# A change to a kernel

A Trainium2 kernel in raw Bass. Each change is traced through the code before it is run; then its result is given, and at the end why.

## The inputs

From the reference program:

~~~python
kernel_name = 'mk_seq_postln_d1_jaxref_r8_92af12'
~~~

The reference program's inputs, by name, type and shape:

~~~text
L0_attn_x: float32 [8, 1024, 128]
L0_attn_gamma: float32 [128]
L0_attn_beta: float32 [128]
L0_attn_f_in_w: float32 [512, 128]
L0_attn_f_conv_w: float32 [256, 1, 4]
L0_attn_f_conv_b: float32 [256]
L0_attn_f_xproj_w: float32 [40, 256]
L0_attn_f_dt_w: float32 [256, 8]
L0_attn_f_dt_b: float32 [256]
L0_attn_f_A_log: float32 [256, 16]
L0_attn_f_D: float32 [256]
L0_attn_f_out_w: float32 [128, 256]
L0_attn_b_in_w: float32 [512, 128]
L0_attn_b_conv_w: float32 [256, 1, 4]
L0_attn_b_conv_b: float32 [256]
L0_attn_b_xproj_w: float32 [40, 256]
L0_attn_b_dt_w: float32 [256, 8]
L0_attn_b_dt_b: float32 [256]
L0_attn_b_A_log: float32 [256, 16]
L0_attn_b_D: float32 [256]
L0_attn_b_out_w: float32 [128, 256]
L0_ffn_Wg: float32 [128, 8]
L0_ffn_bg: float32 [8]
L0_ffn_W0: float32 [8, 128, 512]
L0_ffn_b0: float32 [8, 512]
L0_ffn_W1: float32 [8, 128, 512]
L0_ffn_b1: float32 [8, 512]
L0_ffn_W2: float32 [8, 512, 128]
L0_ffn_b2: float32 [8, 128]
~~~

## The kernel

This version passes the check below. Parts that the changes do not touch are left out, as marked.

~~~python
from contextlib import ExitStack
import concourse.bass as bass
import numpy as np
from concourse import mybir
F32 = mybir.dt.float32
BF16 = mybir.dt.bfloat16
ALU = mybir.AluOpType
ACT = mybir.ActivationFunctionType
AX_X = mybir.AxisListType.X
EXP_LN_TABLES = "natural_log_exp_and_others"
B, L, D = 8, 1024, 128
P = 128
DI = 2 * D
NH = DI // P
N = 16
TAPS = 4
R = 8
CH = 512
NC = L // CH
BLK = L // P
CB = CH // P
NSEG = 2 * NC
STEPS = NSEG * N
E = 8
HID = 512
HB = HID // P
UNITS = NC * E
# ... lines 28 to 40 stand in the diff
         12: ("comb", 0), 13: ("combT", 0), 14: ("b2", 0)}
# ... lines 42 to 73 stand in the diff
    if k in Z_SLOTS:
        s = Z_SLOTS[k]
        events.append(("z", 0 if s else 1, s, 0))
    if r == 0 and 0 <= u < UNITS:
        events.append(("gates", -1, u))
# ... lines 79 to 88 stand in the diff
def before(b, count):
    if isinstance(b, int):
        return sum(count(i) for i in range(-1, b))
    return before(1, count) + (b - 1) * count(1)
def tiles_of(b):
    return [e for e in events_of(b) if e[0] in SCRATCH_TILES]
def norms_of(b):
    return [e for e in events_of(b) if e[0] == "spread"]
def iterations(eng, do):
    do(-1)
    do(0)
    with eng.Fori(1, B - 1) as b:
        do(b)
    do(B - 1)
    do(B)
FFN = [("g", HB * e[2] + j) if e[0] == "gates" else ("h", e[2]) for e in ITERATION
       if e[0] in ("gates", "hidden") for j in range(HB if e[0] == "gates" else 1)]
FFN_AT = {t: i for i, t in enumerate(FFN)}
HG_SLOTS = 4
FFN_BANKS = 2
assert len(FFN) == 2 * SUBS
def build(nc, a, out):
    x_rows = a["x"].rearrange("b (c p) d -> b p c d", p=P)
    out_rows = out.rearrange("b (c p) d -> b p c d", p=P)
    with ExitStack() as ctx:
        def sb(name, shape, dt=F32):
            return ctx.enter_context(nc.sbuf_tensor(name, shape, dt))
        def psum(name, shape, dt=F32):
            return ctx.enter_context(nc.psum_tensor(name, shape, dt))
        def sem(name):
# ... lines 119 to 136 stand in the diff
        wg = sb("wg", [P, E])
        bg = sb("bg", [P, E])
        w0 = sb("w0", [P, E, HID])
# ... lines 140 to 143 left out
        b2 = sb("b2", [E, D])
        xn = sb("xn", [P, BLK, D])
        res = sb("res", [P, BLK, D])
        stats = sb("stats", [P, BLK, 6])
        mean = sb("mean", [P, BLK])
        apart = sb("apart", [P, BLK])
        rstd = sb("rstd", [P, BLK])
        var = sb("var", [P, BLK])
# ... lines 152 to 171 stand in the diff
        work = sb("work", [P, BLK, E])
        first = sb("first", [P, BLK, E])
        second = sb("second", [P, BLK, E])
# ... lines 175 to 177 left out
        vmax = sb("vmax", [P, BLK])
        gap = sb("gap", [P, BLK])
        ratio = sb("ratio", [P, BLK])
# ... lines 181 to 208 stand in the diff
            sem(n) for n in ("tile_ready", "g_ready", "hg_ready", "hg_used", "unit_added"))
        def wait(eng, s, value):
            if not (isinstance(value, int) and value <= 0):
                eng.wait_ge(s, value)
        def tile_count(b, tile):
            return before(b, lambda i: len(tiles_of(i))) + tiles_of(b).index(tile) + 1
        def tile_wait(eng, b, tile):
            wait(eng, scratch_ready, tile_count(b, tile))
        def left_wait(eng, b, tile):
            wait(eng, scratch_free, tile_count(b, tile))
        def last_count(b, k):
            s, n = divmod(k, N)
            d, c = divmod(s, NC)
            return b * 2 * (NC - 1) * N + (d * (NC - 1) + c) * N + n + 1
# ... lines 223 to 229 stand in the diff
            mamba_loads += [
# ... lines 231 to 246 stand in the diff
            (w2[:], a["W2"].rearrange("e (j p) d -> p e j d", p=P)),
            (b0[:], a["b0"]), (b1[:], a["b1"]),
            (b2[:], a["b2"]),
# ... lines 250 to 252 left out
        def _(sp):
            sp.sem_inc(stored, 16)
            sp.dma_start(xn[:], x_rows[0]).then_inc(x_loaded, 16)
            for dst, src in mamba_loads:
                sp.dma_start(dst, src).then_inc(mamba_loaded, 16)
            sp.dma_start(res[:], x_rows[0]).then_inc(res_loaded, 16)
# ... lines 259 to 312 stand in the diff
                if name == "xnT":
                    if i == 0:
                        pe.wait_ge(xn_ready, q + 1)
                    claim(b)
                    d, g = divmod(i, NC)
                    for j in range(CB):
                        r = g * CB + j
                        mm = pe.transpose(scratch[:, j * P:(j + 1) * P], xn[:, (BLK - 1 - r) if d else r, :],
                                          (flip if d else ident)[:])
                elif name == "u":
                    claim(b)
                    for t in range(TAPS):
                        mm = pe.matmul(scratch[:], in_u[:, d, t, i * P:(i + 1) * P],
# ... lines 326 to 361 stand in the diff
                    claim(b)
                    for j in range(CB):
                        mm = pe.transpose(scratch[:, j * P:(j + 1) * P], x1[:, i * CB + j, :], ident[:])
                elif name == "logits":
                    claim(b)
                    for j in range(BLK):
                        mm = pe.matmul(scratch[:, j * E:(j + 1) * E], x1T[:, j * P:(j + 1) * P], wg[:],
                                       start=True, stop=True)
                elif name == "combT":
# ... lines 371 to 373 left out
                    for j in range(CB):
                        mm = pe.matmul(scratch[0:E, j * P:(j + 1) * P], comb[:, i * CB + j, :], ident[:],
                                       start=True, stop=True)
                elif name == "b2":
                    claim(b)
                    for j in range(CB):
                        r = i * CB + j
                        mm = pe.matmul(scratch[:, j * D:(j + 1) * D], combT[:, r * P:(r + 1) * P], b2[:],
                                       start=True, stop=True)
                mm.then_inc(scratch_ready, 1)
            def ffn_tile(q, kind, sub):
                at = FFN_AT[(kind, sub)]
# ... lines 386 to 390 left out
                pe.matmul(ffn_in[:, at % FFN_BANKS, :], (w1 if kind == "g" else w0)[:, e, j * P:(j + 1) * P],
                          x1T[:, c * CH:(c + 1) * CH], start=True, stop=True).then_inc(tile_ready, 1)
            def down(q, sub):
                u, j = divmod(sub, HB)
                pe.wait_ge(hg_ready, q * SUBS + sub + 1)
                if j == 0 and u:
                    wait(pe, unit_added, q * UNITS + u)
                for i in range(CB):
                    mm = pe.matmul(ffn_out[:, i, :], hg[:, sub % HG_SLOTS, i * P:(i + 1) * P], w2[:, u % E, j, :],
                                   start=(j == 0 and i == 0), stop=(j == HB - 1), skip_group_check=True)
                mm.then_inc(hg_used, 1)
            def iteration(b):
                claimed.clear()
# ... lines 404 to 415 stand in the diff
                        for j in range(HB):
                            ffn_tile(b + off, "g", arg[0] * HB + j)
                    elif name == "hidden":
                        ffn_tile(b + off, "h", *arg)
                    elif name == "down":
# ... lines 421 to 445 stand in the diff
                act.activation(rstd[:], var[:], ACT.Ln).then_inc(log_ready, 1)
                act.wait_ge(log_ready, nth + 1)
                act.activation(rstd[:], rstd[:], ACT.Exp, scale=-0.5).then_inc(root_ready, 1)
            def gates(q, u):
                if u >= 2:
                    wait(act, hg_ready, q * SUBS + (u - 1) * HB)
                for j in range(HB):
                    at = FFN_AT[("g", u * HB + j)]
                    act.wait_ge(tile_ready, q * 2 * SUBS + at + 1)
                    act.activation(g_act[:, u % 2, j, :], ffn_in[:, at % FFN_BANKS, :], ACT.Silu,
                                   bias=b1[:, u % E, j:j + 1]).then_inc(g_ready, 1)
                if FFN_FROM + 3 * u not in Z_SLOTS:
                    exp_ln_tables()
# ... lines 459 to 489 stand in the diff
                        left_wait(act, b, event)
# ... lines 491 to 525 stand in the diff
                    elif name == "gates":
                        gates(b + off, *arg)
                    elif name in SCRATCH_TILES:
                        scratch_tile(b, b + off, event)
            act.wait_ge(mamba_loaded, 16 * len(mamba_loads))
            exp_ln_tables()
# ... lines 532 to 555 stand in the diff
            def links(b):
                return sum(LINKS.get(e[0], 0) for e in events_of(b))
            def link(b, ins):
                linked[0] += 1
                ins.then_inc(chain, 1)
                dve.wait_ge(chain, before(b, links) + linked[0])
            def spread_over(v):
                return v[:].rearrange("p (i o) -> p i o", o=1).to_broadcast([P, BLK, E])
            def stats_of(b, q, which):
# ... lines 565 to 571 stand in the diff
                    ins = dve.bn_stats(stats[:, i, :], (xn, res, x1)[which][:, i, :])
                ins.then_inc(stats_ready, 1)
            def spread(b, event):
# ... lines 575 to 582 left out
                dve.tensor_tensor(var[:], var[:], apart[:], ALU.add).then_inc(var_ready, 1)
            def normal(b, q, which, nth):
# ... lines 585 to 590 left out
                if which == 1:
                    dve.wait_ge(stored, 16 * (q + 1))
                for i in range(BLK):
                    ins = dve.tensor_scalar(dst[:, i, :], src[:, i, :], mean[:, i:i + 1], rstd[:, i:i + 1],
                                            ALU.subtract, ALU.mult)
# ... lines 596 to 627 stand in the diff
                dve.wait_ge(tile_ready, q * 2 * SUBS + at + 1)
                dve.wait_ge(g_ready, q * SUBS + sub + 1)
                if sub >= HG_SLOTS:
                    wait(dve, hg_used, q * SUBS + sub + 1 - HG_SLOTS)
                dve.scalar_tensor_tensor(hg[:, sub % HG_SLOTS, :], ffn_in[:, at % FFN_BANKS, :], b0[:, u % E, j:j + 1],
                                         g_act[:, u % 2, j, :], ALU.add, ALU.mult).then_inc(hg_ready, 1)
            def add_unit(b, q, u):
                c, e = divmod(u, E)
                dve.wait_ge(hg_used, q * SUBS + HB * (u + 1))
                if u:
                    wait(dve, unit_added, q * UNITS + u)
                else:
                    left_wait(dve, b, ("b2", -1, 0, 1))
                for i in range(CB):
                    r = c * CB + i
                    ins = dve.scalar_tensor_tensor(x1[:, r, :], ffn_out[:, i, :], comb[:, r, e:e + 1], x1[:, r, :],
                                                   ALU.mult, ALU.add)
                ins.then_inc(unit_added, 1)
# ... lines 646 to 652 left out
            def best_two(b):
                left_wait(dve, b, ("logits", -1, 0, 0))
# ... lines 655 to 659 left out
                dve.tensor_tensor(gap[:], m2[:], m1[:], ALU.subtract).then_inc(gap_ready, 1)
            def shares(b, q):
# ... lines 662 to 667 left out
                dve.tensor_tensor(comb[:], first[:], second[:], ALU.add).then_inc(comb_ready, 1)
            def scratch_rows(i):
                return scratch[:].rearrange("p (i e) -> p i e", i=i)
            def iteration(b):
# ... lines 672 to 674 left out
                for event in events_of(b):
# ... lines 676 to 680 left out
                        stats_of(b, q, arg[1])
                    elif name == "spread":
                        spread(b, event)
# ... lines 684 to 718 stand in the diff
                        shares(b, q)
                    elif name == "b2":
# ... lines 721 to 727 stand in the diff
                assert not isinstance(b, int) or linked[0] == links(b), (linked, links(b))
            dve.memset(xnT[:, :, 0:TAPS - 1], 0.0).then_inc(pad_ready, 1)
            dve.wait_ge(mamba_loaded, 16 * len(mamba_loads))
            for i in range(2):
                dve.tensor_tensor(in_u[:, i], taps(i).rearrange("p e t -> p t e"),
                                  in_w[:, i:i + 1, 0:DI].to_broadcast([P, TAPS, DI]), ALU.mult).then_inc(taps_ready, 1)
            iterations(dve, iteration)
def kernel(**inputs):
    import numpy as _np
    import concourse.bacc as _bacc
    from concourse import mybir as _mybir
    from concourse.bass_utils import run_bass_kernel_spmd as _run
# ... lines 740 to 756 left out
    rows = _np.arange(3 * BC)[:, None] % BC == _np.arange(BC)[None, :]
# ... lines 758 to 769 left out
~~~

## The check

Each version is built for the chip and then run in the instruction-level simulator with its race detector on. The run must end, and the outputs must be finite and agree with the reference within bounds. A version can fail by a data race, a semaphore race, a deadlock, NaN or inf, wrong values, a read of memory that it has not written, or a refusal by the build. The simulator fills memory that was never written with NaN and refuses most reads of bytes that still belong to an earlier tile.

## Change 1, to the kernel above

~~~diff
--- before.py
+++ after.py
@@ -28,13 +28,16 @@
 SUBS = UNITS * HB
 EPS = 1e-5
 NEG = -3.0e38
+DT_AT = 32
+XR = DT_AT + R
 BC = 2 * N
-XR = 3 * BC + R
+C_SLOTS = 4
+DIAGS = 3
 DIRS = ("f_", "b_")
-PREPARE = {0: ("u", 0), 1: ("u", 1), 8: ("xdbl", 0), 9: ("rest", 0),
-           10: ("dt", 0), 11: ("dt", 1), 12: ("low", 0), 13: ("dtu", 0)}
+PREPARE = {3: (("u", 0),), 4: (("u", 1),), 8: (("xdbl", 0), ("bT", 0)), 9: (("dt", 0),), 10: (("dt", 1),),
+           11: (("dtu", 0),), 12: (("dtuT", 0),), 13: (("dtuT", 1),)}
 Z_SLOTS = {6: 1, 23: 2, 38: 3, 53: 0}
-FINISH = {1: ("gate", 0), 2: ("turn", 0), 3: ("turn", 1), 4: ("out", 0), 5: ("residual", 0)}
+FINISH = {1: ("gate", 0), 3: ("out", 0), 4: ("flip", 0)}
 NEXT_NORM = {17: ("stats", 0), 18: ("spread", 0), 20: ("normal", 0), 29: ("xnT", 0), 30: ("xnT", 1),
              45: ("xnT", 2), 46: ("xnT", 3)}
 ROUTE = {6: ("stats", 1), 7: ("spread", 1), 8: ("normal", 1), 9: ("x1T", 0), 10: ("logits", 0), 11: ("best", 0),
@@ -42,32 +45,36 @@
 SECOND = ("x1T", "combT", "b2")
 OUT_NORM = {61: ("stats", 2), 62: ("spread", 2), 63: ("normal", 2)}
 FFN_FROM = 11
+SP_EVENTS = {2: ("store", -2), 12: ("res_load", 0), 52: ("xn_load", 2)}
 def slot_events(k):
     def at(step):
         return step // STEPS, step % STEPS
     seg, local = divmod(k, N)
     u, r = divmod(k - FFN_FROM, 3)
-    events = [("c_row", *at(k + 2)), ("decay", *at(k + 2))]
+    events = [("diag", *at(k + 2)), ("c_load", *at(k + 3)), ("decay", *at(k + 2)), ("drive", *at(k + 1), 0)]
     hidden = [("hidden", -1, u * HB + j) for j in ((), (0, 1), (2, 3))[r] if 0 <= u < UNITS]
     events += hidden
-    events += [("scan", 0, k), ("sum", *at(k - 2))]
+    events += [("scan", 0, k), ("product", 0, k), ("sum", *at(k - 2)), ("drive", *at(k + 1), 1)]
     tiles = []
     if local in FINISH:
         name, i = FINISH[local]
-        tiles.append((name, (seg - 1) // NSEG, (seg - 1) % NSEG, i))
-    if local in PREPARE:
-        name, i = PREPARE[local]
+        s = (seg - 1) % NSEG
+        if name != "flip" or s >= NC:
+            tiles.append((name, (seg - 1) // NSEG, s, i))
+    for name, i in PREPARE.get(local, ()):
         tiles.append((name, (seg + 1) // NSEG, (seg + 1) % NSEG, i))
-        if name == "dt" and i == 0:
-            tiles.append(("mid", (seg + 1) // NSEG, (seg + 1) % NSEG, 0))
+        if name == "xdbl":
+            tiles.append(("c_store", (seg + 1) // NSEG, (seg + 1) % NSEG, i))
     for table, off in ((NEXT_NORM, 1), (ROUTE, -1), (OUT_NORM, -1)):
         if k in table:
             tiles.append((table[k][0], off, 0, table[k][1]))
     events += tiles
+    if k in SP_EVENTS:
+        events.append(SP_EVENTS[k])
     for du, j in ((), ((-1, 2), (-1, 3)), ((0, 0), (0, 1)))[r]:
         if 0 <= u + du < UNITS:
             events.append(("down", -1, (u + du) * HB + j))
-    events += [("product",) + e[1:] for e in hidden]
+    events += [("hg",) + e[1:] for e in hidden]
     if r == 1 and 0 <= u - 1 < UNITS:
         events.append(("add", -1, u - 1))
     later = [(e[0], e[1], e[2], 1) for e in tiles if e[0] in SECOND]
@@ -79,10 +86,9 @@
     if k in Z_SLOTS:
         s = Z_SLOTS[k]
         later.append(("z", 0 if s else 1, s, 1))
-    events.append(("b_row", *at(k + 1)))
     return events + later
 ITERATION = [e for k in range(STEPS) for e in slot_events(k)]
-SCRATCH_TILES = ("u", "z", "xdbl", "dt", "turn", "out", "xnT", "x1T", "logits", "combT", "b2")
+SCRATCH_TILES = ("u", "z", "xdbl", "bT", "dt", "dtuT", "out", "flip", "xnT", "x1T", "logits", "combT", "b2")
 LINKS = {"spread": 2, "normal": 4, "stats": 0, "best": 12, "comb": 5}
 def events_of(b):
     return [e for e in ITERATION if not isinstance(b, int) or 0 <= b + e[1] < B]
@@ -119,18 +125,19 @@
             return ctx.enter_context(nc.semaphore(name))
         ident = sb("ident", [P, P])
         flip = sb("flip", [P, P])
-        pick = sb("pick", [3 * BC, BC], BF16)
         prio = sb("prio", [P, E])
         in_w = sb("in_w", [P, 2, 2 * DI])
         in_u = sb("in_u", [P, 2, TAPS, DI])
         conv_b = sb("conv_b", [P, 2, NH])
         xproj = sb("xproj", [P, 2, NH, XR])
+        b_proj = sb("b_proj", [P, 2, NH, N])
         dt_w = sb("dt_w", [XR, 2, DI])
         dt_b = sb("dt_b", [P, 2, NH])
         a_log = sb("a_log", [P, 2, NH, N])
         a_exp = sb("a_exp", [P, 2, NH, N])
         a_neg = sb("a_neg", [P, 2, NH, N])
         d_skip = sb("d_skip", [P, 2, NH])
+        d_diag = sb("d_diag", [P, 2, NH, P])
         out_w = sb("out_w", [P, 2, NH, D])
         gamma = sb("gamma", [P, 1])
         beta = sb("beta", [P, 1])
@@ -152,20 +159,18 @@
         newton = sb("newton", [P, BLK])
         xnT = sb("xnT", [P, 2, TAPS - 1 + L])
         uc = sb("uc", [P, NH, CH])
-        gate = sb("gate", [P, 2, CB, DI])
-        parts = sb("parts", [3 * BC, 2, CH], BF16)
-        rest = sb("rest", [P, CH])
-        dt_low = rest
-        mid = sb("mid", [3 * BC, CH], BF16)
+        gate = sb("gate", [P, 2, NH, CH])
+        x_rows_dt = sb("x_rows_dt", [XR, CH])
+        bT = sb("bT", [P, 2, CB, N])
+        diag = sb("diag", [P, DIAGS, CB, P])
+        rows = sb("rows", [P, CB, D])
         dt = sb("dt", [P, 2, NH, CH])
-        dtu = sb("dtu", [P, 2, NH, CH])
-        du = sb("du", [P, NH, CH])
+        dtu = sb("dtu", [P, NH, CH])
+        dtuT = sb("dtuT", [P, 2, CB, DI])
         decay = sb("decay", [P, 4, NH, CH])
-        c_rep = sb("c_rep", [P, 4, CH])
+        c_rep = sb("c_rep", [P, C_SLOTS, CH])
         state = sb("state", [P, 4, NH, CH])
         last = sb("last", [P, N, NH])
-        one = sb("one", [P, NH])
-        y_turn = du
         x1 = sb("x1", [P, BLK, D])
         x1T = sb("x1T", [P, L])
         logits = sb("logits", [P, BLK, E])
@@ -181,28 +186,27 @@
         wsum = sb("wsum", [P, BLK])
         weight1 = sb("weight1", [P, BLK])
         weight2 = sb("weight2", [P, BLK])
-        combT = uc[0:E].rearrange("e h t -> e (h t)")
+        combT = sb("combT", [E, L])
         g_act = sb("g_act", [P, 2, HB, CH])
         hg = sb("hg", [P, HG_SLOTS, CH])
-        b_rep = psum("b_rep", [P, CH])
-        drive = psum("drive", [P, CH])
+        drive = psum("drive", [P, NH, CH])
         scratch = psum("scratch", [P, CH])
-        y_acc = psum("y_acc", [P, CB, DI])
+        y_acc = psum("y_acc", [P, NH, CH])
         ffn_in = psum("ffn_in", [P, FFN_BANKS, CH])
         ffn_out = psum("ffn_out", [P, CB, D])
+        c_rows = nc.dram_tensor("c_rows", [2, N, CH], F32).ap()
         mamba_loaded, ffn_loaded = sem("mamba_loaded"), sem("ffn_loaded")
         x_loaded, res_loaded, rows_ready, stored = (sem(n) for n in ("x_loaded", "res_loaded", "rows_ready", "stored"))
-        a_ready, one_ready, pad_ready = sem("a_ready"), sem("one_ready"), sem("pad_ready")
+        a_ready, zero_ready, pad_ready = sem("a_ready"), sem("zero_ready"), sem("pad_ready")
         stats_ready, var_ready, log_ready, root_ready = sem("stats_ready"), sem("var_ready"), sem("log_ready"), sem("root_ready")
         scratch_ready, scratch_free, chain = sem("scratch_ready"), sem("scratch_free"), sem("chain")
         xn_ready, taps_ready, uc_ready = sem("xn_ready"), sem("taps_ready"), sem("uc_ready")
-        hi_ready, rest_ready, mid_ready, parts_ready = sem("hi_ready"), sem("rest_ready"), sem("mid_ready"), sem("parts_ready")
         exp_ready, soft_ready, dt_ready = sem("exp_ready"), sem("soft_ready"), sem("dt_ready")
-        dtu_ready, du_ready = sem("dtu_ready"), sem("du_ready")
-        b_ready, c_ready, c_copied = sem("b_ready"), sem("c_ready"), sem("c_copied")
+        dtu_ready, diag_ready = sem("dtu_ready"), sem("diag_ready")
+        c_stored = sem("c_stored")
+        c_loaded = [sem(f"c_loaded_{i}") for i in range(C_SLOTS)]
         decay_ready, drive_ready, scan_ready = sem("decay_ready"), sem("drive_ready"), sem("scan_ready")
-        summed_rows = sem("summed_rows")
-        last_ready, ch_ready, summed, gated = sem("last_ready"), sem("ch_ready"), sem("summed"), sem("gated")
+        last_ready, product_ready, summed, gated = sem("last_ready"), sem("product_ready"), sem("summed"), sem("gated")
         x1_ready, gap_ready, ratio_ready, comb_ready = (
             sem(n) for n in ("x1_ready", "gap_ready", "ratio_ready", "comb_ready"))
         tile_ready, g_ready, hg_ready, hg_used, unit_added = (
@@ -223,7 +227,7 @@
         def taps(i):
             return state[:, i].rearrange("p h t -> p (h t)").rearrange("p (e t) -> p e t", t=TAPS)
         mamba_loads = [
-            (ident[:], a["ident"]), (flip[:], a["flip"]), (pick[:], a["pick"]), (prio[:], a["prio"]),
+            (ident[:], a["ident"]), (flip[:], a["flip"]), (prio[:], a["prio"]),
             (gamma[:], a["gamma"].rearrange("(p o) -> p o", o=1)), (beta[:], a["beta"].rearrange("(p o) -> p o", o=1)),
         ]
         for i, d in enumerate(DIRS):
@@ -231,16 +235,15 @@
                 (in_w[:, i, :], a[d + "in_w"]),
                 (taps(i), a[d + "conv_w"].rearrange("(o e) t -> o e t", o=1).to_broadcast([P, DI, TAPS])),
                 (conv_b[:, i], a[d + "conv_b"]),
-                (dt_w[3 * BC:XR, i, :], a[d + "dt_w"]),
+                (dt_w[DT_AT:XR, i, :], a[d + "dt_w"]),
                 (dt_b[:, i], a[d + "dt_b"]),
                 (a_log[:, i], a[d + "A_log"].rearrange("(h p) n -> p h n", p=P)),
                 (d_skip[:, i], a[d + "D"]),
                 (out_w[:, i], a[d + "out_w"].rearrange("(h p) d -> p h d", p=P)),
-                (xproj[:, i, :, 3 * BC:XR], a[d + "xproj_w"][:, 0:R].rearrange("(h p) r -> p h r", p=P)),
+                (xproj[:, i, :, DT_AT:XR], a[d + "xproj_w"][:, 0:R].rearrange("(h p) r -> p h r", p=P)),
+                (xproj[:, i, :, 0:N], a[d + "xproj_w"][:, R + N:R + 2 * N].rearrange("(h p) r -> p h r", p=P)),
+                (b_proj[:, i], a[d + "xproj_w"][:, R:R + N].rearrange("(h p) r -> p h r", p=P)),
             ]
-            for c in range(3):
-                mamba_loads.append((xproj[:, i, :, c * BC:(c + 1) * BC],
-                                    a[d + "xproj_w"][:, R:R + BC].rearrange("(h p) r -> p h r", p=P)))
         ffn_loads = [
             (wg[:], a["Wg"]), (bg[:], a["bg"].rearrange("(o e) -> o e", o=1).to_broadcast([P, E])),
             (w0[:], a["W0"].rearrange("e d h -> d e h")), (w1[:], a["W1"].rearrange("e d h -> d e h")),
@@ -259,54 +262,61 @@
             for dst, src in ffn_loads:
                 sp.dma_start(dst, src).then_inc(ffn_loaded, 16)
             for b in range(-1, B + 1):
-                if 0 < b < B:
-                    sp.wait_ge(x1_ready, b)
-                    sp.dma_start(res[:], x_rows[b]).then_inc(res_loaded, 16)
-                if b + 2 < B:
-                    tile_wait(sp, b, ("xnT", 1, 0, 2 * NC - 1))
-                    sp.dma_start(xn[:], x_rows[b + 2]).then_inc(x_loaded, 16)
-                if b > 0:
-                    sp.wait_ge(rows_ready, b)
-                    sp.dma_start(out_rows[b - 1], x1[:]).then_inc(stored, 16)
+                for name, off, *arg in events_of(b):
+                    q = b + off
+                    if name == "c_store":
+                        s = arg[0]
+                        left_wait(sp, b, ("xdbl", off, s, 0))
+                        if q * NSEG + s >= 2:
+                            for i in range(C_SLOTS):
+                                sp.wait_ge(c_loaded[i], 16 * (N // C_SLOTS) * (q * NSEG + s - 1))
+                        sp.dma_start(c_rows[s % 2], x_rows_dt[0:N, :]).then_inc(c_stored, 16)
+                    elif name == "c_load":
+                        s, n = divmod(arg[0], N)
+                        if n == 0:
+                            sp.wait_ge(c_stored, 16 * (q * NSEG + s + 1))
+                        wait(sp, product_ready, q * STEPS + arg[0] - C_SLOTS + 1)
+                        sp.dma_start(c_rep[:, arg[0] % C_SLOTS, :],
+                                     c_rows[s % 2, n:n + 1, :].to_broadcast([P, CH])).then_inc(c_loaded[arg[0] % C_SLOTS], 16)
+                    elif name == "res_load" and b > 0:
+                        sp.wait_ge(x1_ready, b)
+                        sp.dma_start(res[:], x_rows[b]).then_inc(res_loaded, 16)
+                    elif name == "xn_load":
+                        tile_wait(sp, b, ("xnT", 1, 0, 2 * NC - 1))
+                        sp.dma_start(xn[:], x_rows[b + 2]).then_inc(x_loaded, 16)
+                    elif name == "store":
+                        sp.wait_ge(rows_ready, q + 1)
+                        sp.dma_start(out_rows[q], x1[:]).then_inc(stored, 16)
+            sp.wait_ge(rows_ready, B)
+            sp.dma_start(out_rows[B - 1], x1[:]).then_inc(stored, 16)
             sp.wait_ge(stored, 16 * (B + 1))
         @block.tensor
         def _(pe):
             claimed = []
-            def claim(b, c_step=None):
-                if not claimed or claimed[-1][0] == "C":
-                    ahead = c_step if c_step is not None else 0 if b < 0 else B * STEPS
-                    wait(pe, c_copied, claimed[-1][1] if claimed else ahead)
-                if not claimed or claimed[-1][0] != "C":
-                    mine = len([t for t in claimed if t[0] != "C"])
-                    wait(pe, scratch_free, before(b, lambda i: len(tiles_of(i))) + mine)
-                claimed.append(("tile",) if c_step is None else ("C", c_step + 1))
-            def b_row(q, k):
+            def claim(b):
+                wait(pe, scratch_free, before(b, lambda i: len(tiles_of(i))) + len(claimed))
+                claimed.append(b)
+            def drive_half(b, off, k, h):
+                q = b + off
                 s, n = divmod(k, N)
-                wait(pe, drive_ready, NH * (q * STEPS + k))
-                pe.matmul(b_rep[:], pick[:, n:n + 1].to_broadcast([3 * BC, P]), parts[:, s % 2, :], start=True, stop=True).then_inc(b_ready, 1)
-            def c_row(b, q, k):
-                s, n = divmod(k, N)
-                if n == 0:
-                    pe.wait_ge(parts_ready, q * NSEG + s + 1)
-                claim(b, q * STEPS + k)
-                pe.matmul(scratch[:], pick[:, N + n:N + n + 1].to_broadcast([3 * BC, P]), parts[:, s % 2, :],
-                          start=True, stop=True).then_inc(c_ready, 1)
-            def sum_states(b, q, k):
+                if n == 0 and h == 0:
+                    left_wait(pe, b, ("dtuT", off, s, 1))
+                if h == 0:
+                    pe.wait_ge(diag_ready, q * STEPS + k + 1)
+                wait(pe, scan_ready, NH * (q * STEPS + k - 1) + h + 1)
+                for i in range(CB):
+                    mm = pe.matmul(drive[:, h, i * P:(i + 1) * P], dtuT[:, s % 2, i, h * P:(h + 1) * P],
+                                   diag[:, k % DIAGS, i, :], start=True, stop=True)
+                mm.then_inc(drive_ready, 1)
+            def sum_states(q, k):
                 s, n = divmod(k, N)
                 if n == 0:
                     wait(pe, gated, q * NSEG + s)
-                    pe.wait_ge(du_ready, q * NSEG + s + 1)
-                    for i in range(CB):
-                        for h in range(NH):
-                            pe.matmul(y_acc[:, i, h * P:(h + 1) * P], du[:, h, i * P:(i + 1) * P], ident[:],
-                                      start=(i % 2 == 0 and h == 0), stop=False, is_transpose=True,
-                                      skip_group_check=True)
-                pe.wait_ge(ch_ready, q * STEPS + k + 1)
-                for i in range(CB):
                     for h in range(NH):
-                        mm = pe.matmul(y_acc[:, i, h * P:(h + 1) * P], state[:, k % 4, h, i * P:(i + 1) * P],
-                                       ident[:], start=False, stop=(n == N - 1), is_transpose=True,
-                                       skip_group_check=True)
+                        pe.matmul(y_acc[:, h, :], d_diag[:, s // NC, h, :], uc[:, h, :], start=True, stop=False)
+                pe.wait_ge(product_ready, q * STEPS + k + 1)
+                for h in range(NH):
+                    mm = pe.matmul(y_acc[:, h, :], ident[:], state[:, k % 4, h, :], start=False, stop=(n == N - 1))
                 mm.then_inc(summed, 1)
             def scratch_tile(b, q, name, s, i):
                 d, c = divmod(s, NC)
@@ -326,36 +336,45 @@
                                        xnT[:, d, c * CH + t:c * CH + t + CH], start=(t == 0), stop=(t == TAPS - 1))
                 elif name == "z":
                     claim(b)
-                    for j in range(2):
-                        t0 = TAPS - 1 + c * CH + (2 * i + j) * P
-                        mm = pe.matmul(scratch[:, j * DI:(j + 1) * DI], xnT[:, d, t0:t0 + P],
-                                       in_w[:, d, DI:2 * DI], start=True, stop=True)
+                    t0 = TAPS - 1 + c * CH
+                    mm = pe.matmul(scratch[:], in_w[:, d, DI + i * P:DI + (i + 1) * P], xnT[:, d, t0:t0 + CH],
+                                   start=True, stop=True)
                 elif name == "xdbl":
                     pe.wait_ge(uc_ready, q * NSEG + s + 1)
                     claim(b)
                     for h in range(NH):
                         mm = pe.matmul(scratch[0:XR, :], xproj[:, d, h, :], uc[:, h, :], start=(h == 0),
                                        stop=(h == NH - 1))
-                elif name == "dt":
-                    if i == 0:
-                        pe.wait_ge(hi_ready, q * NSEG + s + 1)
-                    claim(b)
-                    mm = pe.matmul(scratch[:], dt_w[3 * BC:XR, d, i * P:(i + 1) * P], dt_low[3 * BC:XR, :],
-                                   start=True, stop=True)
-                elif name == "turn":
-                    if i == 0:
-                        pe.wait_ge(gated, q * NSEG + s + 1)
-                    claim(b)
-                    for j in range(CB):
-                        at = CB - 1 - j if d else j
-                        mm = pe.transpose(scratch[:, at * P:(at + 1) * P],
-                                          gate[:, s % 2, j, i * P:(i + 1) * P], (flip if d else ident)[:])
-                elif name == "out":
+                elif name == "bT":
                     claim(b)
                     for j in range(CB):
                         for h in range(NH):
-                            mm = pe.matmul(scratch[:, j * D:(j + 1) * D], y_turn[:, h, j * P:(j + 1) * P],
+                            mm = pe.matmul(scratch[:, j * N:(j + 1) * N], uc[:, h, j * P:(j + 1) * P],
+                                           b_proj[:, d, h, :], start=(h == 0), stop=(h == NH - 1))
+                elif name == "dt":
+                    claim(b)
+                    mm = pe.matmul(scratch[:], dt_w[DT_AT:XR, d, i * P:(i + 1) * P], x_rows_dt[DT_AT:XR, :],
+                                   start=True, stop=True)
+                elif name == "dtuT":
+                    if i == 0:
+                        pe.wait_ge(dtu_ready, q * NSEG + s + 1)
+                    claim(b)
+                    for j in range(2):
+                        for h in range(NH):
+                            mm = pe.transpose(scratch[:, (j * NH + h) * P:(j * NH + h + 1) * P],
+                                              dtu[:, h, (2 * i + j) * P:(2 * i + j + 1) * P], ident[:])
+                elif name == "out":
+                    pe.wait_ge(gated, q * NSEG + s + 1)
+                    claim(b)
+                    for j in range(CB):
+                        for h in range(NH):
+                            mm = pe.matmul(scratch[:, j * D:(j + 1) * D], gate[:, s % 2, h, j * P:(j + 1) * P],
                                            out_w[:, d, h, :], start=(h == 0), stop=(h == NH - 1))
+                elif name == "flip":
+                    claim(b)
+                    for j in range(CB):
+                        mm = pe.matmul(scratch[:, (CB - 1 - j) * D:(CB - j) * D], flip[:], rows[:, j, :],
+                                       start=True, stop=True)
                 elif name == "x1T":
                     if i == 0:
                         pe.wait_ge(x1_ready, q + 1)
@@ -404,12 +423,10 @@
                 if not isinstance(b, int):
                     pe.wait_ge(ffn_loaded, 16 * len(ffn_loads))
                 for name, off, *arg in events_of(b):
-                    if name == "c_row":
-                        c_row(b, b + off, *arg)
-                    elif name == "b_row":
-                        b_row(b + off, *arg)
+                    if name == "drive":
+                        drive_half(b, off, *arg)
                     elif name == "sum":
-                        sum_states(b, b + off, *arg)
+                        sum_states(b + off, *arg)
                     elif name in SCRATCH_TILES:
                         scratch_tile(b, b + off, name, *arg)
                     elif name == "gates":
@@ -421,25 +438,22 @@
                         down(b + off, *arg)
             pe.wait_ge(mamba_loaded, 16 * len(mamba_loads))
             pe.wait_ge(taps_ready, 2)
+            pe.wait_ge(zero_ready, 1)
+            pe.wait_ge(a_ready, 2 + 2 * NH)
             pe.wait_ge(pad_ready, 1)
             iterations(pe, iteration)
         @block.scalar
         def _(act):
             def exp_ln_tables():
                 act.preload_act_table_set(EXP_LN_TABLES)
-            def copy_c(q, k):
-                wait(act, ch_ready, q * STEPS + k - 3)
-                act.wait_ge(c_ready, q * STEPS + k + 1)
-                act.activation(c_rep[:, k % 4, :], scratch[:], ACT.Copy).then_inc(c_copied, 1)
             def decays(q, k):
                 s, n = divmod(k, N)
                 if n == 0:
                     act.wait_ge(dt_ready, q * NSEG + s + 1)
-                wait(act, scan_ready, NH * (q * STEPS + k - 3))
                 for h in range(NH):
-                    e = act.activation(decay[:, k % 4, h, :], dt[:, s % 2, h, :], ACT.Exp,
-                                       scale=a_neg[:, s // NC, h, n:n + 1])
-                e.then_inc(decay_ready, 1)
+                    wait(act, scan_ready, NH * (q * STEPS + k - 4) + h + 1)
+                    act.activation(decay[:, k % 4, h, :], dt[:, s % 2, h, :], ACT.Exp,
+                                   scale=a_neg[:, s // NC, h, n:n + 1]).then_inc(decay_ready, 1)
             def root(b, event):
                 nth = before(b, lambda i: len(norms_of(i))) + norms_of(b).index(event)
                 act.wait_ge(var_ready, nth + 1)
@@ -459,31 +473,33 @@
             def scratch_tile(b, q, event):
                 name, off, s, i = event
                 d, c = divmod(s, NC)
-                if name != "b2":
-                    tile_wait(act, b, event)
+                if name in ("b2", "flip") or name == "out" and d == 0:
+                    return
+                tile_wait(act, b, event)
                 if name == "xnT":
                     t0 = TAPS - 1 + (i % NC) * CH
                     act.activation(xnT[:, i // NC, t0:t0 + CH], scratch[:], ACT.Identity,
                                    bias=beta[:], scale=gamma[:]).then_inc(scratch_free, 1)
                 elif name == "u":
                     wait(act, dtu_ready, q * NSEG + s)
+                    wait(act, summed, q * STEPS + N * (s - 1) + 1)
                     act.activation(uc[:, i, :], scratch[:], ACT.Identity,
                                    bias=conv_b[:, d, i:i + 1]).then_inc(scratch_free, 1)
                 elif name == "z":
-                    act.activation(gate[:, s % 2, 2 * i:2 * i + 2, :],
-                                   scratch[:].rearrange("p (i e) -> p i e", i=2), ACT.Silu).then_inc(scratch_free, 1)
+                    ins = act.activation(gate[:, s % 2, i, :], scratch[:], ACT.Silu).then_inc(scratch_free, 1)
                     if i == 1:
                         left_wait(act, b, ("u", 0 if s else 1, s, 1))
                         act.activation(uc[:], uc[:], ACT.Silu).then_inc(uc_ready, 1)
                         exp_ln_tables()
                 elif name == "xdbl":
-                    wait(act, summed_rows, q * NSEG + s - 1)
-                    act.activation(rest[0:XR, :], scratch[0:XR, :], ACT.Copy).then_inc(scratch_free, 1)
-                    left_wait(act, b, event)
-                    act.activation(parts[:, s % 2, :], rest[0:3 * BC, :], ACT.Copy).then_inc(hi_ready, 1)
+                    wait(act, c_stored, 16 * (q * NSEG + s))
+                    act.activation(x_rows_dt[:], scratch[0:XR, :], ACT.Copy).then_inc(scratch_free, 1)
+                elif name == "bT":
+                    wait(act, diag_ready, q * STEPS + N * (s - 1))
+                    act.activation(bT[:, s % 2], scratch[:, 0:CB * N].rearrange("p (i n) -> p i n", i=CB),
+                                   ACT.Copy).then_inc(scratch_free, 1)
                 elif name == "dt":
-                    wait(act, drive_ready, NH * (q * STEPS + N * (s - 1)))
-                    act.activation(dtu[:, s % 2, i, :], scratch[:], ACT.Identity, bias=dt_b[:, d, i:i + 1])
+                    act.activation(dtu[:, i, :], scratch[:], ACT.Identity, bias=dt_b[:, d, i:i + 1])
                     act.activation(dt[:, s % 2, i, :], scratch[:], ACT.Abs,
                                    bias=dt_b[:, d, i:i + 1]).then_inc(scratch_free, 1)
                     if i == NH - 1:
@@ -491,35 +507,29 @@
                         act.activation(dt[:, s % 2], dt[:, s % 2], ACT.Exp, scale=-1.0).then_inc(exp_ready, 1)
                         act.wait_ge(exp_ready, q * NSEG + s + 1)
                         act.activation(dt[:, s % 2], dt[:, s % 2], ACT.Ln, bias=1.0).then_inc(soft_ready, 1)
-                elif name == "turn":
-                    act.activation(y_turn[:, i, :], scratch[:], ACT.Copy).then_inc(scratch_free, 1)
+                elif name == "dtuT":
+                    wait(act, drive_ready, NH * (q * STEPS + N * (s - 1)))
+                    act.activation(dtuT[:, s % 2, 2 * i:2 * i + 2, :], scratch[:].rearrange("p (j e) -> p j e", j=2),
+                                   ACT.Copy).then_inc(scratch_free, 1)
                 elif name == "out":
-                    act.activation(rest[:], scratch[:], ACT.Copy).then_inc(scratch_free, 1)
+                    act.activation(rows[:], scratch[:].rearrange("p (j e) -> p j e", j=CB),
+                                   ACT.Copy).then_inc(scratch_free, 1)
                 elif name == "x1T":
                     act.activation(x1T[:, i * CH:(i + 1) * CH], scratch[:], ACT.Copy).then_inc(scratch_free, 1)
                 elif name == "logits":
                     act.activation(logits[:], scratch[:, 0:BLK * E].rearrange("p (i e) -> p i e", i=BLK),
                                    ACT.Copy).then_inc(scratch_free, 1)
                 elif name == "combT":
-                    if not isinstance(b, int) or b < B:
-                        wait(act, dtu_ready, b * NSEG + 2)
                     act.activation(combT[:, i * CH:(i + 1) * CH], scratch[0:E, :], ACT.Copy).then_inc(scratch_free, 1)
             def iteration(b):
                 if not isinstance(b, int):
                     act.wait_ge(ffn_loaded, 16 * len(ffn_loads))
                 for event in events_of(b):
                     name, off, *arg = event
-                    if name == "c_row":
-                        copy_c(b + off, *arg)
-                    elif name == "decay":
+                    if name == "decay":
                         decays(b + off, *arg)
                     elif name == "spread":
                         root(b, event)
-                    elif name == "mid":
-                        s = arg[0]
-                        act.wait_ge(rest_ready, (b + off) * NSEG + s + 1)
-                        act.activation(parts[BC:2 * BC, s % 2, :], rest[BC:2 * BC, :], ACT.Copy)
-                        act.activation(mid[2 * BC:, :], rest[2 * BC:3 * BC, :], ACT.Copy).then_inc(mid_ready, 1)
                     elif name == "comb":
                         act.wait_ge(gap_ready, b + off + 1)
                         act.activation(ratio[:], gap[:], ACT.Exp).then_inc(ratio_ready, 1)
@@ -532,24 +542,40 @@
             act.activation(a_exp[:], a_log[:], ACT.Exp).then_inc(a_ready, 1)
             act.wait_ge(a_ready, 1)
             act.activation(a_neg[:], a_exp[:], ACT.Copy, scale=-1.0).then_inc(a_ready, 1)
-            act.wait_ge(a_ready, 2)
+            for i in range(2):
+                for h in range(NH):
+                    act.activation(d_diag[:, i, h, :], ident[:], ACT.Copy, scale=d_skip[:, i, h:h + 1]).then_inc(a_ready, 1)
+            act.wait_ge(a_ready, 2 + 2 * NH)
             iterations(act, iteration)
         @block.gpsimd
         def _(pool):
-            pool.memset(one[:], 1.0).then_inc(one_ready, 1)
-            pool.wait_ge(one_ready, 1)
-            with pool.Fori(0, B) as b:
-                for k in range(STEPS):
-                    s, n = divmod(k, N)
-                    pool.wait_ge(scan_ready, NH * (b * STEPS + k + 1))
-                    pool.wait_ge(c_copied, b * STEPS + k + 1)
-                    if s % NC < NC - 1:
-                        pool.tensor_tensor(last[:, n, :], state[:, k % 4, :, CH - 1], one[:],
-                                           ALU.mult).then_inc(last_ready, 1)
-                        pool.wait_ge(last_ready, last_count(b, k))
-                    pool.tensor_tensor(state[:, k % 4], state[:, k % 4],
-                                       c_rep[:, k % 4:k % 4 + 1, :].to_broadcast([P, NH, CH]),
-                                       ALU.mult).then_inc(ch_ready, 1)
+            def diagonal(b, off, k):
+                q = b + off
+                s, n = divmod(k, N)
+                if n == 0:
+                    left_wait(pool, b, ("bT", off, s, 0))
+                wait(pool, drive_ready, NH * (q * STEPS + k - DIAGS + 1))
+                pool.affine_select(diag[:, k % DIAGS], bT[:, s % 2, :, n:n + 1].to_broadcast([P, CB, P]),
+                                   [[0, CB], [1, P]], ALU.is_equal, 0.0, base=0,
+                                   channel_multiplier=-1).then_inc(diag_ready, 1)
+            def times_c(q, k):
+                s, n = divmod(k, N)
+                if s % NC < NC - 1:
+                    pool.wait_ge(last_ready, last_count(q, k))
+                else:
+                    pool.wait_ge(scan_ready, NH * (q * STEPS + k + 1))
+                pool.wait_ge(c_loaded[k % C_SLOTS], 16 * (q * (STEPS // C_SLOTS) + k // C_SLOTS + 1))
+                pool.tensor_tensor(state[:, k % 4], state[:, k % 4],
+                                   c_rep[:, k % C_SLOTS:k % C_SLOTS + 1, :].to_broadcast([P, NH, CH]),
+                                   ALU.mult).then_inc(product_ready, 1)
+            def iteration(b):
+                for name, off, *arg in events_of(b):
+                    if name == "diag":
+                        diagonal(b, off, *arg)
+                    elif name == "product":
+                        times_c(b + off, *arg)
+            pool.memset(xproj[:, :, :, N:DT_AT], 0.0).then_inc(zero_ready, 1)
+            iterations(pool, iteration)
         @block.vector
         def _(dve):
             linked = [0]
@@ -565,7 +591,7 @@
                 if which == 0:
                     dve.wait_ge(x_loaded, 16 * (q + 1))
                 elif which == 1:
-                    dve.wait_ge(summed_rows, (q + 1) * NSEG)
+                    left_wait(dve, b, ("flip", -1, NSEG - 1, 0))
                 else:
                     dve.wait_ge(unit_added, (q + 1) * UNITS)
                 for i in range(BLK):
@@ -596,32 +622,26 @@
                 ins.then_inc(done, 1)
             def scan_step(q, k):
                 s, n = divmod(k, N)
-                if n == 0:
-                    dve.wait_ge(dtu_ready, q * NSEG + s + 1)
-                dve.wait_ge(b_ready, q * STEPS + k + 1)
+                wait(dve, summed, q * STEPS + k - 3)
+                if s % NC:
+                    dve.wait_ge(last_ready, last_count(q, k - N))
                 for h in range(NH):
-                    wait(dve, scan_ready, NH * (q * STEPS + k) + h)
-                    dve.tensor_tensor(drive[:], dtu[:, s % 2, h, :], b_rep[:], ALU.mult).then_inc(drive_ready, 1)
-                    if h == 0:
-                        dve.wait_ge(decay_ready, q * STEPS + k + 1)
-                        wait(dve, summed, q * STEPS + k - 3)
-                        if s % NC:
-                            dve.wait_ge(last_ready, last_count(q, k - N))
                     dve.wait_ge(drive_ready, NH * (q * STEPS + k) + h + 1)
-                    dve.tensor_tensor_scan(state[:, k % 4, h, :], decay[:, k % 4, h, :], drive[:],
+                    dve.wait_ge(decay_ready, NH * (q * STEPS + k) + h + 1)
+                    dve.tensor_tensor_scan(state[:, k % 4, h, :], decay[:, k % 4, h, :], drive[:, h, :],
                                            last[:, n, h:h + 1] if s % NC else 0.0, ALU.mult,
                                            ALU.add).then_inc(scan_ready, 1)
+                    if h == 0 and k and (k - 1) // N % NC < NC - 1:
+                        dve.wait_ge(scan_ready, NH * (q * STEPS + k))
+                        dve.tensor_copy(last[:, (k - 1) % N, :],
+                                        state[:, (k - 1) % 4, :, CH - 1]).then_inc(last_ready, 1)
             def times_u(q, s):
                 dve.wait_ge(soft_ready, q * NSEG + s + 1)
-                dve.scalar_tensor_tensor(dt[:, s % 2], dtu[:, s % 2], 0.0, dt[:, s % 2], ALU.max,
+                dve.scalar_tensor_tensor(dt[:, s % 2], dtu[:], 0.0, dt[:, s % 2], ALU.max,
                                          ALU.add).then_inc(dt_ready, 1)
                 dve.wait_ge(uc_ready, q * NSEG + s + 1)
-                wait(dve, summed, q * STEPS + N * (s - 1) + 1)
-                for h in range(NH):
-                    ins = dve.tensor_scalar(du[:, h, :], uc[:, h, :], d_skip[:, s // NC, h:h + 1], None, ALU.mult)
-                ins.then_inc(du_ready, 1)
                 dve.wait_ge(dt_ready, q * NSEG + s + 1)
-                dve.tensor_tensor(dtu[:, s % 2], dt[:, s % 2], uc[:], ALU.mult).then_inc(dtu_ready, 1)
+                dve.tensor_tensor(dtu[:], dt[:, s % 2], uc[:], ALU.mult).then_inc(dtu_ready, 1)
             def hidden(q, sub):
                 u, j = divmod(sub, HB)
                 at = FFN_AT[("h", sub)]
@@ -684,35 +704,21 @@
                     elif name == "normal":
                         nth = before(b, lambda i: len(norms_of(i))) + norms_of(b).index(("spread", off, *arg))
                         normal(b, q, arg[1], nth)
-                    elif name == "rest":
-                        s = arg[0]
-                        dve.wait_ge(hi_ready, q * NSEG + s + 1)
-                        dve.tensor_tensor(rest[0:3 * BC, :], rest[0:3 * BC, :], parts[:, s % 2, :],
-                                          ALU.subtract).then_inc(rest_ready, 1)
-                    elif name == "low":
-                        s = arg[0]
-                        dve.wait_ge(mid_ready, q * NSEG + s + 1)
-                        dve.tensor_tensor(parts[2 * BC:, s % 2, :], rest[2 * BC:3 * BC, :], mid[2 * BC:, :],
-                                          ALU.subtract).then_inc(parts_ready, 1)
                     elif name == "dtu":
                         times_u(q, arg[0])
                     elif name == "gate":
                         s = arg[0]
                         dve.wait_ge(summed, q * STEPS + N * (s + 1))
-                        for g in range(2):
-                            ins = dve.tensor_tensor(gate[:, s % 2, 2 * g:2 * g + 2, :], y_acc[:, 2 * g:2 * g + 2, :],
-                                                    gate[:, s % 2, 2 * g:2 * g + 2, :], ALU.mult)
+                        for h in range(NH):
+                            ins = dve.tensor_tensor(gate[:, s % 2, h, :], y_acc[:, h, :], gate[:, s % 2, h, :], ALU.mult)
                         ins.then_inc(gated, 1)
-                    elif name == "residual":
+                    elif name == "flip" or name == "out" and arg[0] < NC:
                         d, c = divmod(arg[0], NC)
                         at = CB * (NC - 1 - c if d else c)
                         dve.wait_ge(res_loaded, 16 * (q + 1))
-                        if d:
-                            wait(dve, summed_rows, q * NSEG + arg[0])
-                        left_wait(dve, b, ("out", off, *arg))
+                        tile_wait(dve, b, event)
                         dve.scalar_tensor_tensor(res[:, at:at + CB, :], res[:, at:at + CB, :], 1.0 if d else 2.0,
-                                                 rest[:].rearrange("p (i e) -> p i e", i=CB), ALU.mult,
-                                                 ALU.add).then_inc(summed_rows, 1)
+                                                 scratch_rows(CB), ALU.mult, ALU.add).then_inc(scratch_free, 1)
                     elif name == "best":
                         best_two(b)
                     elif name == "comb":
@@ -721,7 +727,7 @@
                         tile_wait(dve, b, event)
                         rows = x1[:, arg[1] * CB:(arg[1] + 1) * CB, :]
                         dve.tensor_tensor(rows, scratch_rows(CB), rows, ALU.add).then_inc(scratch_free, 1)
-                    elif name == "product":
+                    elif name == "hg":
                         hidden(q, *arg)
                     elif name == "add":
                         add_unit(b, q, *arg)
~~~

### Trace

1. Hunks in order.
- Constants: XR 104 to 40, DT_AT=32, C_SLOTS=4, DIAGS=3; PREPARE, FINISH and SP_EVENTS tables.
- `slot_events`: `c_row`, `b_row`, `mid` leave; `diag`, `c_load`, `c_store`, two `drive` halves, `product` (Pool) and `hg` (the old DVE `product`) enter.
- Memory: `parts`, `rest`, `mid`, `du`, `pick`, `one` go; `b_proj`, `d_diag`, `x_rows_dt`, `bT`, `diag`, `rows`, `dtuT`, an own `combT` and DRAM `c_rows` come; `drive` becomes two banks, `b_rep` goes.
- SP: an event loop with C stores and loads. PE: drive by diagonal matmul, sum by identity. ACT: no C copy. Pool: `affine_select` and C product. DVE: scans, `last` copies, residual straight from `scratch`.

2. PSUM banks: drive 2, scratch 1, y_acc 2, ffn_in 2, ffn_out 1, which makes 8. Each `drive[:, h, :]` and `y_acc[:, h, :]` is one 2 KiB bank.

3. SBUF bytes per partition, since growth is about 10.7 KiB.
- Through `out_w`, gamma and beta: 21208. wg/bg, w0, w1, w2, b0, b1, b2 bring 71192 (w1, w2, b0, b1 sized from their uses).
- xn, res, statistics: 79736. xnT 8216, uc 4096, gate 8192: 100240. x_rows_dt 2048, bT 512, diag 6144, rows 2048: 110992. dt 8192, dtu 4096, dtuT 8192: 131472. decay 16384, c_rep 8192, state 16384, last 128: 172560.
- x1, x1T, router tiles: about 181968. combT 4096, g_act 16384, hg 8192: 210640.
- Lines 175 to 177 are left out; three router tiles would add at most 768, giving 211408. The Trainium skill's SBUF page puts trn2's usable space at about 208 KiB, 212992 bytes. It fits, with about 1.5 KiB over before small padding.

4. Can the drive half overwrite what a scan reads? Drive k waits `scan_ready, NH * (q*STEPS+k-1) + h + 1`: for k=1, h=0 that is 1, scan 0 of half 0. DVE waits `drive_ready` NH*k+h+1, and PE posts h0 then h1 per step, so the count identifies the half. PE fills one bank while DVE reads the other. The four column matmuls with start=True are each complete alone, so clearing the bank's bits harms nothing.

5. Diagonals. Pool writes slot k%3 after `drive_ready` NH*(k-2), so drives through k-3 are done. PE waits `diag_ready` k+1. The pattern gives j - p, kept where equal to zero, else 0.0: B[n, token] on the diagonal. `dtuT` slices [token, channel] as stationary give channel by token times B, which is the old product. `bT` is rewritten after diag_ready N*(s-1), when segment s-2's diagonals are done; `dtuT` likewise by drive_ready. Both reads begin with `left_wait` on the tile carrying the same offset: slot 63 has drive (1,0) and dtuT (1,0,1) at slot 61, in one iteration.

6. State ring and `last`. Scan k waits summed k-3, so sum k-4 is finished before slot k%4 is reused. The copy in scan k, after h=0, waits scan_ready NH*k and reads slot (k-1)%4. Pool multiplies in place only after `last_ready` reaches last_count(k), or scan_ready for odd segments. k=15 is copied at k=16; k=63 is in an odd segment and needs none. Copies per item are 32, matching `b * 2 * (NC-1) * N`. Scan 16 waits last count 1, scan 31 waits 16. The next overwrite of `last[:, n]` comes a segment later on DVE behind a scan_ready wait.

7. Does this ring deadlock? Product k needs scan k+1 h0, which needs drive k+1 h0 (PE slot k), decay k+1, and sum k-3 or earlier (summed k-2). PE slot k issues drive k+1 h0, sum k-2, drive k+1 h1. Sum k-2 needs product k-2, hence scan k-1. Pool slot k issues diag k+2, needing drives through k-1, before product k. Every dependency points backwards; no cycle.

8. C rows. `c_store` waits `left_wait(sp, ..., "xdbl")`, then for segment 2 c_loaded[i] >= 64, four loads per slot of segment 0; thus DRAM slot s%2 has been read. c_load n=0 waits c_stored; later n follow that wait on the SP queue. Load arg waits product arg-4; each slot has its own semaphore with at most one DMA in flight, as the DMA page asks. Pool's count at k=5 is 32, the second load of slot 1. ACT's overwrite of `x_rows_dt` waits c_stored for the earlier segment. All counts use 16.

9. SP order. `store` at slot 2 waits rows_ready from the preceding slot 63; c_load through step 5 is already issued. `res_load` at 12 waits the normal at 8, with loads through 15 issued. xn_load at 52 follows xnT at 46. The last store stands after the loop, and `stored` totals 16*(B+1) with the initial increment. No hang appears.

10. Unwritten memory? xproj columns 16:32 are memset by Pool and PE waits `zero_ready`; 0:16 and 32:40 are loaded. x_rows_dt's 40 rows come from one M=40 result. dt operands both start at partition 32. d_diag makes 4 increments, so a_ready ends at 2+4=6, which PE awaits.

11. `uc` reuse: the skip matmul reads uc at local slot 2. ACT's next `u` at local 3 waits summed N*(s-1)+1, the increment after that read; dtu_ready covers DVE, and scratch order covers xdbl and bT. `dtu` is now single: PE's transposes precede the next `dt` tile in scratch order, and DVE's rewrite waits dt_ready.

12. Is the mixed increment of `scratch_free` by ACT and DVE a semaphore race? Each claim waits for every previous tile's free, and the freeing engine waits `scratch_ready` for its own tile, so increments are serial. ACT returns early for `b2`, `flip` and forward `out`, exactly the ones DVE frees.

13. Flip: ACT writes `rows` for s>=2, PE's flip claim waits that free. Block j lands in CB-1-j and tokens reverse. DVE adds with factor 1.0; forward uses 2.0, as before. The DVE local `rows` only shadows inside its own iteration. Stats 1 waits the flip of segment 3 at slot 4, before slot 6.

14. y_acc: one start=True per bank per segment, sixteen accumulating identity matmuls, stop at n=15. `gate` waits summed N*(s+1), next segment waits `gated`. Gate's z values are ordered through scratch_free and uc_ready. `combT` leaving `uc` explains the removed dtu_ready wait.

15. Remaining doubt: the builder's acceptance of `is_equal` in `affine_select` and a pointer scale with Copy, which the Trainium skill does not rule out (an ACTIVATE's scale may be a per-partition pointer), and the narrow SBUF margin. Pipeline counts agree everywhere traced. The riskiest new access is Pool's in-place product against the `last` copy, closed by `pool.wait_ge(last_ready, last_count(q, k))`. A pass is expected; failing that, a build refusal is likeliest.

Verdict before the run: it passes the check (chance of passing: 79 in 100).

### Result

The version failed with a data race.

~~~text
RaceCondition: Single-core race (core 0)
WRITE(diag) without proper synchronization with prior op WRITE(diag) which is Pool instruction #131, but this WRITE is only synchronized with Pool instructions through #127.
Prior Instruction I-10481 :  PL TensorScalarAffineSelect wait:S[drive_ready]>=122 out=[dt.float32@diag_set:[[1536, 128], [1, 512]]] in=[R[Pool_zero], dt.float32@bT_set+79:[[128, 128], [16, 4], [0, 128]]] base=0 pattern=[[0, 4], [1, 128]] channel_multiplier=-1 compare_op=AluOpType.is_equal fill_value=nan  update:S[diag_ready]++1
Current Instruction I-10487 :  PL TensorScalarAffineSelect wait:S[drive_ready]>=124 out=[dt.float32@diag_set:[[1536, 128], [1, 512]]] in=[R[Pool_zero], dt.float32@bT_set:[[128, 128], [16, 4], [0, 128]]] base=0 pattern=[[0, 4], [1, 128]] channel_multiplier=-1 compare_op=AluOpType.is_equal fill_value=nan  update:S[diag_ready]++1
~~~

## Trying a fix

Pool instruction #131, I-10481, waits `drive_ready` 122 and reads `bT` at +79, so it is step 63 of item 0: 2 * (63 - 2). I-10487 waits 124 and reads `bT` at +0: step 0 of item 1, 2 * (64 - 2). Both write slot 0, because 63 % 3 and 0 % 3 are 0. `k % DIAGS` restarts with each item, and STEPS is 64, no multiple of the new `DIAGS = 3`. The wait covers drives through step 61 only, so step 63's diagonal may be overwritten unread. A repair needs a ring that divides 64, or a special wait at step 0. Two slots keep the one formula true everywhere; four would cost 2048 more bytes against a narrow margin. The rings of four already divide 64.

~~~diff
--- before.py
+++ after.py
@@ -33,5 +33,5 @@
 BC = 2 * N
 C_SLOTS = 4
-DIAGS = 3
+DIAGS = 2
 DIRS = ("f_", "b_")
 PREPARE = {3: (("u", 0),), 4: (("u", 1),), 8: (("xdbl", 0), ("bT", 0)), 9: (("dt", 0),), 10: (("dt", 1),),
~~~

Step 0 now shares a slot with step 62 of the item before, and its wait becomes 126, which is every drive through step 62. PE's `diag_ready` wait orders the earlier Pool write too. The tighter ring makes diagonal k+2 wait for drive k, which needs diagonal k, scan k-1 and sum k-3 at most, all issued without it, so no cycle appears. SBUF shrinks by 2048 bytes. The remaining risk is a second fault hidden behind this early stop. Chance of passing: 86 in 100.

The patched version passed the check.

The run confirms that a two-slot ring closes the race and that no second fault hid behind it in this check; the patched version was not run on a chip. The patch cures the fault: `wait(pool, drive_ready, NH * (q * STEPS + k - DIAGS + 1))` now names the slot's last reader in every item. It gives up one diagonal of lead, since diagonal k+2 must wait for drive k instead of drive k-1. A dividing ring or a special wait at step 0 is not the only repair: a slot taken from the running step count, or a wait strong enough at every step, would do as well. The other printed rings need no mending.

## Why change 1 failed

A slot taken from `k % DIAGS` and a wait counted by `q * STEPS + k` agree across items only if `DIAGS` divides `STEPS`. Before the change there was no diagonal ring: B went through the single `b_rep`, guarded by the running `drive_ready` count, and the rings over k had four slots.

A chip could be harmed. PE's drive 63 may read a diagonal already replaced by the next item's. The Trainium skill's overview says that the engines synchronize only through semaphores, and the `drive_ready` count that Pool waited for here, 124, is reached before drive 63 has run.

The trace in hindsight. Step 5 went wrong. It states "Pool writes slot k%3 after `drive_ready` NH*(k-2), so drives through k-3 are done", which is right inside one item. It then treats k as one running number and never follows the ring across the item boundary.

The printed line `("diag", *at(k + 2))` shows the crossing, for it turns slot 62 into step 0 of the next item. Step 5 did look at that boundary, but only for `bT` and `dtuT`. The rings that steps 6 and 8 checked have four slots, which divide 64, or, for `c_rows`, two, which divide the four segments, so their sums survive the wrap.

Step 15's "Pipeline counts agree everywhere traced" therefore overreached, and its named risk, the `last` copy, was not the place. Its fallback of a build refusal was wrong as well; the patched version builds and passes.

To carry over. When a ring's slot comes from an index that restarts per item while its wait counts globally, check that the ring length divides the steps per item, or that the wait at the wrap covers the slot's real last reader. Run the last step of one item against the first of the next.
